# Gated cross-attention followed by a one-expert-per-token routed feed-forward layer

A Trainium2 kernel in raw Bass, and a series of changes to it. Each change is traced through the code, then its result is given.

Five engine programs in one block run the kernel, and named semaphores alone order them. A loop of `STEPS` software-pipelines 16 sequences: score halves, maxima, shifted scores, value products and the output projection each trail by a fixed lag, with three PSUM pairs reused through `home` and `ahead`. Gating runs in four groups of four sequences, after which the pool engine scatters each token's row into its expert's region of `rows_dram`. The expert stage then works through 23 tiles of 128 rows in rings of six buffers; the first 5 tiles start from `early_table`, the rest from `late_table`.

## The inputs

The reference program's inputs, by name, type and shape:

~~~text
x: float32 [16, 128, 128]
ctx_1024: float32 [16, 128, 128]
g_xattn: float32 [1]
g_ffn: float32 [1]
L0_xattn_Wq: float32 [128, 128]
L0_xattn_bq: float32 [128]
L0_xattn_Wk: float32 [128, 128]
L0_xattn_bk: float32 [128]
L0_xattn_Wv: float32 [128, 128]
L0_xattn_bv: float32 [128]
L0_xattn_Wo: float32 [128, 128]
L0_xattn_bo: float32 [128]
L0_ffn_gate_w: float32 [128, 8]
L0_ffn_gate_b: float32 [8]
L0_ffn_w1: float32 [8, 128, 512]
L0_ffn_b1: float32 [8, 512]
L0_ffn_w2: float32 [8, 512, 128]
L0_ffn_b2: float32 [8, 128]
~~~

## The kernel

This version passes the check below. Parts that the changes do not touch are left out, as marked.

~~~python
import numpy as np
import concourse.bass as bass
from concourse import mybir
from contextlib import ExitStack
SEQS, QLEN, D = 16, 128, 128
HEADS, HD = 16, 8
EXPERTS, HID = 8, 512
TOKENS = SEQS * QLEN
P = 128
CHUNK = 4
CT = CHUNK * QLEN
CHUNKS = SEQS // CHUNK
PAIRS = HEADS // 2
TERMS = 6
SLOTS = 8
HALVES = 2
ROWS = 64
RING = 2
NPART = 3
VW = HD + 1
VZ = 2 * VW
HC = HID // P
CAP = TOKENS + P
TILES = TOKENS // P + EXPERTS - 1
XW = D + EXPERTS
RW = 144
SCALE_AT, SHIFT_AT, TOKEN_AT = XW, XW + 1, XW + 2
WROW = HID + HC * D + HC
WARM = 10
EPS = 1e-5
GROUP = CHUNK
GROUPS = SEQS // GROUP
EARLY = -(-((SEQS - GROUP) * QLEN - EXPERTS * (P - 1)) // P)
LATE = TILES - EARLY
FIRST_PACK = (("wk", D), ("bk", 1), ("wq", D), ("bq", 1), ("ident", P), ("bv", 1))
VALUE_PACK = (("wv", D),)
LATE_PACK = (("wo", D), ("wog", EXPERTS), ("gate_w", EXPERTS), ("centre", P), ("wo_rows", D), ("bo_col", 1),
             ("expert_no", EXPERTS), ("region", EXPERTS), ("upto", EXPERTS * EXPERTS), ("tiles_no", TILES),
             ("token_no", SEQS), ("spare", RW))
HALF_PACK = (("identb", P), ("before", P))
ROW_PACK = (("bo", D), ("bog", EXPERTS), ("gate_b", EXPERTS), ("gates", 2))
TERM_PARTS = {"q": (0, 1, 2, 0, 1, 0), "k": (0, 0, 0, 1, 1, 2)}
def build(nc, io):
    fp32, bf16 = mybir.dt.float32, mybir.dt.bfloat16
    i32, u32 = mybir.dt.int32, mybir.dt.uint32
    ALU, ACT, AX = mybir.AluOpType, mybir.ActivationFunctionType, mybir.AxisListType
    ds = bass.ds
    rows_dram = nc.dram_tensor("rows_dram", [EXPERTS * CAP + P, RW], fp32, kind="Internal").ap()
    with ExitStack() as ctx:
        def sb(name, shape, dt=fp32):
            return ctx.enter_context(nc.sbuf_tensor(name, shape, dt))
        def sem(name):
            return ctx.enter_context(nc.semaphore(name))
# ... lines 54 to 56 left out
        def field(pack, fields, name, width=None):
            at = 0
            for n, w in fields:
                if n == name:
                    return packs[pack][:, at:at + (width or w)]
                at += w
# ... lines 63 to 104 left out
        best2 = sb("best2", [P, SEQS, 2])
        chosenb = [sb(f"chosenb{g}", [P, GROUP + 1, EXPERTS], bf16) for g in range(GROUPS)]
        earlier = [sb(f"earlier{g}", [P, EXPERTS], bf16) for g in range(GROUPS)]
        apart, lead, pickno, esum, erec, w_a, w_b, weight, place = (
            sb(n, [P, SEQS]) for n in ("apart", "lead", "pickno", "esum", "erec", "w_a", "w_b", "weight", "place"))
# ... lines 110 to 119 left out
        R = 6
        assert EARLY < R
        spaces = {n: stack[n][:, 0:3, :, :].rearrange("p c g t -> p (c g t)").bitcast(fp32) for n in "qk"}
        used = {"q": 0, "k": 0}
        def take(n, place_):
            used[place_] += n
            assert used[place_] <= spaces[place_].shape[-1]
            return spaces[place_][:, used[place_] - n:used[place_]]
# ... lines 128 to 134 left out
        pairs = [ctx.enter_context(nc.psum_tensor(f"pair{i}", [P, 2 * CT], fp32)) for i in range(3)]
        act_bank, dve_bank = (ctx.enter_context(nc.psum_tensor(f"bank{i}", [P, CT], fp32)) for i in (6, 7))
# ... lines 137 to 143 left out
        gate_x = dve_bank[:, 392:392 + CHUNK * EXPERTS]
        ranks = dve_bank[:, 424:424 + (GROUP + 1) * EXPERTS].rearrange("p (t e) -> p t e", e=EXPERTS)
        s_first, s_wv, s_row, s_half, s_late, s_b2 = (
            sem(f"{n}_loaded") for n in ("first_pack", "value_pack", "row_pack", "half_pack", "late_pack", "b2_rows"))
# ... lines 148 to 160 left out
        s_gwp, s_gwc, s_gox, s_wog = (sem(n) for n in ("gate_centred", "gwc_ready", "gate_products_ready", "wog_ready"))
        s_xgp, s_xg, s_xb = sem("x_gate_products_ready"), sem("x_gate_ready"), sem("x_plus_bias_ready")
        s_pool, s_chain = sem("pool_own_order"), sem("dve_own_order")
        s_s1, s_mx, s_nm, s_mt, s_mtc = (sem(n) for n in (
            "score_halves_ready", "maxima_halves_taken", "max_split", "max_transposed", "max_copied"))
        s_mrow = [sem(f"max_rows_stored_{u}") for u in range(4)]
        s_s2, s_exp, s_pv, s_ot, s_ott = (sem(n) for n in (
            "shifted_halves_ready", "probs_halves_ready", "pv_done", "pv_evacuated", "pv_transposed"))
        s_rs, s_norm, s_ht, s_htc, s_wo, s_x1 = (sem(n) for n in (
            "sums_inverted", "heads_normalised", "heads_transposed", "headsT_ready", "output_projected", "x1_ready"))
        s_st2, s_ag2, s_veps2, s_rstd2 = (sem(n) for n in ("x1_stats_ready", "x1_moments_ready", "x1_veps_ready", "x1_rstd_ready"))
        s_shift, s_gexp, s_oh, s_before, s_rank, s_routed = (sem(n) for n in (
            "gate_logits_shifted", "gate_exp_ready", "choice_ready", "earlier_choices_summed", "ranks_ready",
            "row_places_ready"))
        s_scat, s_scat_last = sem("first_rows_scattered"), sem("last_rows_scattered")
        s_taba, s_tabb, s_padrow, s_pad = (sem(n) for n in ("early_table_ready", "late_table_ready", "pad_rows_ready", "pads_stored"))
        s_tile = [sem(f"tile_loaded_{u}") for u in range(R)]
        s_out = [sem(f"result_stored_{u}") for u in range(R)]
        s_wexp, s_b2g, s_w1 = sem("expert_weights_loaded"), sem("b2_gated"), sem("w1_in_place")
        s_z, s_tt, s_ttc, s_up, s_ra, s_rv, s_down, s_xb2, s_res = (sem(n) for n in (
            "rows_scaled", "rows_transposed", "rowsT_ready", "hidden_ready", "relu_by_act", "relu_by_dve",
            "expert_out_ready", "rows_with_b2_ready", "result_ready"))
        class Order:
            def __init__(self, eng, s):
                self.eng, self.sem, self.n = eng, s, 0
            def after(self, ins):
                self.n += 1
                ins.then_inc(self.sem, 1)
                self.eng.wait_ge(self.sem, self.n)
        def wait(eng, s, value):
            if value > 0:
                eng.wait_ge(s, value)
        def chunk(c):
            return slice(c * CHUNK, (c + 1) * CHUNK)
        def tok(u):
            return slice(u * QLEN, (u + 1) * QLEN)
        def seq_of(n):
            return n // CHUNK, tok(n % CHUNK)
        ALL_STACK = 16 * TERMS
        LAG_MT, LAG_S2, LAG_PV, LAG_HT = 1, 2, 3, 4
        STEPS = SEQS + LAG_HT
        FRONT_K, FRONT_Q, FRONT_G = {1: 2, 4: 3}, {2: 2, 5: 3}, {3: 2, 6: 3}
        MOMENTS = {8: 0, 12: 1, 16: 2}
        CHOOSE, WEIGH, PLACE = {9: 0, 13: 1, 17: 2}, {9: 0, 13: 1, 17: 2}, {10: 0, 14: 1, 18: 2}
        def items(n):
            return [n - lag if 0 <= n - lag < SEQS else None for lag in (0, LAG_MT, LAG_S2, LAG_PV, LAG_HT)]
        def pair_uses():
            for n in range(STEPS):
                q, _, s, _, _ = items(n)
                for t in range(HALVES):
                    if s is not None:
                        yield "shifted", s, t
                    if q is not None:
                        yield "score", q, t
                if n in FRONT_K:
                    yield "k", FRONT_K[n], 0
                if n in FRONT_Q:
                    yield "q", FRONT_Q[n], 0
        uses = list(pair_uses())
        home = {use: k % 3 for k, use in enumerate(uses)}
        ahead = {use: uses[k - 3] if k >= 3 else ("start", k, 0) for k, use in enumerate(uses)}
        def front_bank(n, c):
            if c < 2:
                return bank[{"k": (0, 3), "q": (2, 5)}[n][c]]
            return bank[2 * home[n, c, 0]]
        def turned_bank(c):
            return bank[(1, 4)[c]] if c < 2 else bank[2 * home["k", c, 0] + 1]
        def value_bank(c):
            return bank[(6, 7)[c]] if c < 2 else bank[2 * home["q", c, 0] + 1]
        def group(g):
            return slice(g * GROUP, (g + 1) * GROUP)
        def pad(eng, e):
            first = eng.value_load(pad_rows[0:1, e:e + 1], min_val=0, max_val=EXPERTS * CAP)
            eng.dma_start(rows_dram[ds(first, P), :], spare).then_inc(s_pad, 16)
        def out_place(t):
            if t < EARLY - 1:
                return bank[6][:, t * D:(t + 1) * D]
            return bank[5 + (t - EARLY + 1) % 2][:, 0:D]
        PADS_SP = 5
        block = ctx.enter_context(nc.Block())
        @block.sync
        def _(sp):
            def load_x(c):
                sp.dma_start(x[:, chunk(c), 0:D], io["x"][:, chunk(c), :]).then_inc(s_xin[c], 16)
            def load_ctx(c):
                sp.dma_start(ctxT[:, c * CT:(c + 1) * CT], io["ctxT"][:, c * CT:(c + 1) * CT]).then_inc(s_cin[c], 16)
            def slots(c):
                zeros = io["zeros"].to_broadcast([2 * HD, PAIRS * CT])
                for n, slot, source in (("k", 6, io["minus"]), ("k", 7, zeros), ("q", 6, zeros), ("q", 7, zeros)):
                    sp.dma_start(stack[n][slot:P:SLOTS, c].rearrange("r g t -> r (g t)"), source).then_inc(s_slots[c], 16)
            def fill(n, c, k):
                if k == 0:
                    sp.wait_ge(s_high[n], c + 1)
                elif k == 1 and c == 0:
                    sp.wait_ge(s_mid[n], 1)
                else:
                    sp.wait_ge(s_low[n], c + 1)
                for s in range(TERMS):
                    if TERM_PARTS[n][s] == k:
                        sp.dma_start(stack[n][s:P:SLOTS, c], part[n][c % RING][:, k, :]).then_inc(s_stack[n][c], 16)
            def fill_lower(n, c):
                fill(n, c, 1)
                fill(n, c, 2)
# ... lines 264 to 297 left out
            def load_tile(t):
                first = sp.value_load(tab[0:1, TILES + t:TILES + t + 1], min_val=0, max_val=EXPERTS * CAP)
                wait(sp, s_out[t % R], 16 * (t // R))
                sp.dma_start(rows[t % R], rows_dram[ds(first, P), :]).then_inc(s_tile[t % R], 16)
            sp.wait_ge(s_taba, 1)
            sp.wait_ge(s_scat, 16 * (SEQS - GROUP))
            for t in range(EARLY):
                load_tile(t)
            sp.wait_ge(s_padrow, 1)
            for e in range(PADS_SP):
                pad(sp, e)
            sp.wait_ge(s_tabb, 1)
            sp.wait_ge(s_spare, 16)
            sp.wait_ge(s_pad, 16 * EXPERTS)
            sp.wait_ge(s_scat_last, 16 * GROUP)
            for t in range(EARLY, TILES):
                load_tile(t)
            for u in range(R):
                sp.wait_ge(s_out[u], 16 * len(range(u, TILES, R)))
        @block.gpsimd
        def _(pool):
            order = Order(pool, s_pool)
            G = nc.gpsimd
# ... lines 321 to 325 left out
            def powers(c):
                pool.wait_ge(s_veps, c + 1)
                order.after(G.tensor_tensor(rstd[:, chunk(c)], veps[:, chunk(c)], power[:, chunk(c)], ALU.pow))
                order.after(G.tensor_tensor(shift[:, chunk(c)], mv[:, chunk(c), 0], rstd[:, chunk(c)], ALU.mult))
                order.after(G.tensor_scalar(shift[:, chunk(c)], shift[:, chunk(c)], -1.0, 0.0, ALU.mult, ALU.add))
                G.tensor_tensor(std[:, chunk(c)], veps[:, chunk(c)], rstd[:, chunk(c)], ALU.mult).then_inc(s_shift1, 1)
            def normalise(c):
                wait(pool, s_xt, c - RING + 1)
                for b in range(CHUNK):
                    at = c * CHUNK + b
                    ins = G.tensor_scalar(xn[c % RING][:, b, :], x[:, at, 0:D], rstd[:, at:at + 1], shift[:, at:at + 1],
                                          ALU.mult, ALU.add)
                ins.then_inc(s_xn["pool"], 1)
            def lower_parts(n, c):
                pool.wait_ge(s_rest[n], c + 1)
                if c >= RING:
                    pool.wait_ge(s_stack[n][c - RING], ALL_STACK)
                order.after(G.tensor_copy(part[n][c % RING][:, 1, :], rest[n][c % RING][:, :]))
                G.tensor_tensor(part[n][c % RING][:, 2, :], rest[n][c % RING][:, :], part[n][c % RING][:, 1, :], ALU.subtract)\
                 .then_inc(s_low[n], 1)
            def add_bias(c):
                if c == 0:
                    pool.wait_ge(s_gates, 1)
                    pool.wait_ge(s_wog, 1)
                    order.after(G.tensor_tensor(box, box, gates[:, 0:1].to_broadcast([P, XW]), ALU.mult))
                pool.wait_ge(s_xg, c + 1)
                G.tensor_tensor(x[:, chunk(c), :], x[:, chunk(c), :], box.unsqueeze(1).to_broadcast([P, CHUNK, XW]), ALU.add)\
                 .then_inc(s_xb, 1)
            def powers2(g):
                pool.wait_ge(s_veps2, g + 1)
                G.tensor_tensor(rstd2[:, group(g)], veps2[:, group(g)], power[:, group(g)], ALU.pow).then_inc(s_rstd2, 1)
            def sum_earlier(g):
                pool.wait_ge(s_oh, g)
                ones_of = chosenb[g - 1]
                order.after(G.tensor_tensor(earlier[g][:, :], ones_of[:, 0, :], ones_of[:, 1, :], ALU.add))
                order.after(G.tensor_tensor(earlier[g][:, :], earlier[g][:, :], ones_of[:, 2, :], ALU.add))
                if g > 1:
                    order.after(G.tensor_tensor(earlier[g][:, :], earlier[g][:, :], earlier[g - 1][:, :], ALU.add))
                G.tensor_tensor(earlier[g][:, :], earlier[g][:, :], ones_of[:, 3, :], ALU.add).then_inc(s_before, 1)
            def scatter(seqs):
                for t in seqs:
                    pool.wait_ge(s_routed, t // GROUP + 1)
                    pool.indirect_dma_start(rows_dram, bass.IndirectOffsetOnAxis(ap=rowpos[:, t:t + 1], axis=0),
                                            routed[:, t, :], None).then_inc(s_scat if t < SEQS - GROUP else s_scat_last, 16)
            powers(0)
            powers(1)
            normalise(1)
            lower_parts("k", 1)
            powers(2)
            powers(3)
            lower_parts("q", 1)
            normalise(2)
            for n in range(SEQS):
                pool.wait_ge(s_mx, HALVES * (n + 1))
                wait(pool, s_mt, n - 1)
                order.after(G.tensor_copy(nmax[n % 2][:, :, 0, :], smax[n % 2][:, :, :]))
                G.tensor_tensor(nmax[n % 2][:, :, 1, :], smax[n % 2][:, :, :], nmax[n % 2][:, :, 0, :], ALU.subtract)\
                 .then_inc(s_nm, 1)
                if n == 0:
                    add_bias(0)
                elif n == 1:
                    lower_parts("k", 2)
                elif n == 2:
                    lower_parts("q", 2)
                    normalise(3)
                elif n == 3:
                    add_bias(1)
                elif n == 4:
                    lower_parts("k", 3)
                elif n == 5:
                    lower_parts("q", 3)
                elif n == 6:
                    add_bias(2)
                elif n == 7:
                    add_bias(3)
                elif n == 8:
                    powers2(0)
                elif n == 10:
                    sum_earlier(1)
                elif n == 11:
                    scatter((0, 1))
                elif n == 12:
                    powers2(1)
                    scatter((2,))
                elif n == 13:
                    scatter((3,))
                elif n == 14:
                    sum_earlier(2)
            pool.wait_ge(s_b2, 16)
            scatter((4, 5, 6))
            powers2(2)
            scatter((7,))
            G.tensor_scalar(b2g[:, :, :].rearrange("p e d -> p (e d)"), b2g[:, :, :].rearrange("p e d -> p (e d)"),
                            gates[:, 1:2], 0.0, ALU.mult, ALU.add).then_inc(s_b2g, 1)
            sum_earlier(3)
            scatter((8, 9, 10, 11))
            powers2(3)
            scatter((12, 13, 14, 15))
            for t in range(TILES):
                pool.wait_ge(s_res, t + 1)
                pool.indirect_dma_start(io["out"], bass.IndirectOffsetOnAxis(
                    ap=rows[t % R][:, TOKEN_AT:TOKEN_AT + 1].bitcast(u32), axis=0), result[t % R], None,
                    bounds_check=TOKENS - 1, oob_is_err=False).then_inc(s_out[t % R], 16)
        @block.scalar
        def _(act):
            A = nc.scalar.activation
            act.dma_start(packs["first"][:, :], io["first"]).then_inc(s_first, 16)
            act.dma_start(ctxT[:, 0:CT], io["ctxT"][:, 0:CT]).then_inc(s_cin[0], 16)
            act.wait_ge(s_ones, 1)
            A(junk[:, :], onesb[:, 0:1], ACT.Exp)
            act.dma_start(packs["value"][:, :], io["value"]).then_inc(s_wv, 16)
            act.dma_start(packs["late"][:, :], io["late"]).then_inc(s_late, 16)
            act.dma_start(packs["row"][:, :], io["row"].to_broadcast([P, packs["row"].shape[1]])).then_inc(s_row, 16)
            act.dma_start(packs["half"][:, :], io["half"]).then_inc(s_half, 16)
            act.wait_ge(s_first, 16)
            def high(n, c):
                act.wait_ge(s_proj[n], c + 1)
                if c >= RING:
                    act.wait_ge(s_stack[n][c - RING], ALL_STACK)
                A(part[n][c % RING][:, 0, :], front_bank(n, c), ACT.Identity, bias=bk if n == "k" else bq)\
                    .then_inc(s_high[n], 1)
            def middle(n):
                act.wait_ge(s_rest[n], 1)
                A(part[n][0][:, 1, :], rest[n][0][:, :], ACT.Copy).then_inc(s_mid[n], 1)
            def turn_out(c):
                act.wait_ge(s_xt, c + 1)
                wait(act, s_xg, c - RING + 1)
                A(xnT[c % RING][:, :], turned_bank(c), ACT.Copy).then_inc(s_xtc, 1)
            def values(c):
                act.wait_ge(s_v, c + 1)
                for r in range(2):
                    at = r * (VZ + VW)
                    ins = A(vall[:, chunk(c), :, at:at + HD].rearrange("p b j d -> p (b j) d"),
                            value_bank(c).rearrange("p (m r d) -> p m r d", r=2, d=HD)[:, :, r, :], ACT.Copy)
                ins.then_inc(s_vc, 1)
# ... lines 461 to 482 left out
            def exponent(s, t):
                if t == 0:
                    wait(act, s_pv, s - 1)
                act.wait_ge(s_s2, HALVES * s + t + 1)
                A(probs[s % 2][:, t].rearrange("p h g q -> p (h g q)"), pairs[home["shifted", s, t]][:, :], ACT.Exp,
                  scale=HD ** -0.5).then_inc(s_exp, 1)
            def gate_exp(g):
                act.wait_ge(s_shift, g + 1)
                A(escore[:, group(g), :], shifted[:, group(g), :], ACT.Exp).then_inc(s_gexp, 1)
            for n in range(STEPS):
# ... lines 493 to 509 left out
                if h is not None:
                    wait(act, s_wo, h)
                    A(headsT[:, :], heads_turned, ACT.Identity, bias=bv).then_inc(s_htc, 1)
                if s is not None:
# ... lines 514 to 517 left out
                if n in FRONT_Q:
                    high("q", FRONT_Q[n])
                    values(FRONT_Q[n])
                if n in CHOOSE:
                    gate_exp(CHOOSE[n])
            def copy_w1(t):
                e = act.value_load(tab[0:1, t:t + 1], min_val=0, max_val=EXPERTS - 1)
                A(w1cur[t % R], wexp[:, ds(e, 1), HC * D:WROW].rearrange("p a w -> p (a w)"), ACT.Copy).then_inc(s_w1, 1)
            def scale_rows(t):
                act.wait_ge(s_tile[t % R], 16 * (t // R + 1))
                wait(act, s_tt, t - R + 1)
                A(scaled[t % R], rows[t % R][:, 0:D], ACT.Identity, bias=rows[t % R][:, SHIFT_AT:SHIFT_AT + 1],
                  scale=rows[t % R][:, SCALE_AT:SCALE_AT + 1]).then_inc(s_z, 1)
            def turn_rows(t):
                act.wait_ge(s_tt, t + 1)
                wait(act, s_up, t - R + 1)
                A(rowsT[t % R], bank[0][:, 0:P], ACT.Copy).then_inc(s_ttc, 1)
            def relu(t):
                act.wait_ge(s_up, t + 1)
                wait(act, s_down, t - R + 1)
                for c in range(HC if t < EARLY else HC - 1):
                    ins = A(hidT[t % R][:, c, :], bank[1 + t % 2][:, c * P:(c + 1) * P], ACT.Relu,
# ... lines 540 to 558 left out
        def _(dve):
            order = Order(dve, s_chain)
            V = nc.vector
# ... lines 562 to 576 left out
            def take_rest(n, c):
                dve.wait_ge(s_high[n], c + 1)
                wait(dve, s_low[n], c - RING + 1)
                V.scalar_tensor_tensor(out=rest[n][c % RING][:, :], in0=front_bank(n, c), scalar=bk if n == "k" else bq,
                                       in1=part[n][c % RING][:, 0, :], op0=ALU.add, op1=ALU.subtract).then_inc(s_rest[n], 1)
            def low_part(n):
                dve.wait_ge(s_mid[n], 1)
                V.tensor_tensor(part[n][0][:, 2, :], rest[n][0][:, :], part[n][0][:, 1, :], ALU.subtract).then_inc(s_low[n], 1)
            def x_gate(c, where):
                V.tensor_tensor(x[:, chunk(c), D:XW], where.rearrange("p (t e) -> p t e", e=EXPERTS),
                                std[:, chunk(c)].unsqueeze(2).to_broadcast([P, CHUNK, EXPERTS]), ALU.mult).then_inc(s_xg, 1)
# ... lines 588 to 621 left out
            def moments(j):
                dve.wait_ge(s_x1, j + 1)
                V.bn_stats(stats2[:, j, :], routed[:, j, 0:D]).then_inc(s_st2, 1)
            def gather_moments(j):
                dve.wait_ge(s_st2, j + 1)
                V.bn_aggr(mv2[:, j, :], stats2[:, j, :]).then_inc(s_ag2, 1)
            def second_veps(g):
                dve.wait_ge(s_ag2, GROUP * (g + 1))
                V.tensor_scalar(veps2[:, group(g)], mv2[:, group(g), 1], EPS, None, ALU.add).then_inc(s_veps2, 1)
            GE = [P, GROUP, EXPERTS]
            def wide(a):
                return a.unsqueeze(2).to_broadcast(GE)
            def all_rows(a):
                return a.unsqueeze(1).to_broadcast(GE)
            def choose(g):
                of = group(g)
                dve.wait_ge(s_rstd2, g + 1)
                order.after(V.tensor_tensor(logit[:, of, :], routed[:, of, D:XW], wide(rstd2[:, of]), ALU.mult))
                order.after(V.tensor_tensor(logit[:, of, :], logit[:, of, :], all_rows(gate_b), ALU.add))
                for t in range(g * GROUP, (g + 1) * GROUP):
                    ins = V.max(top[:, t, :], logit[:, t, :])
                order.after(ins)
                V.tensor_tensor(shifted[:, of, :], top[:, of, :], top[:, of, 0:1].to_broadcast(GE), ALU.subtract)\
                 .then_inc(s_shift, 1)
                for t in range(g * GROUP, (g + 1) * GROUP):
                    ins = V.max_index(found[:, t, :], top[:, t, :], logit[:, t, :])
                order.after(ins)
                order.after(V.tensor_copy(best2[:, of, :], found[:, of, 0:2]))
                order.after(V.tensor_tensor(apart[:, of], best2[:, of, 1], best2[:, of, 0], ALU.subtract))
            def weigh(g):
                of = group(g)
                dve.wait_ge(s_gexp, g + 1)
                order.after(V.scalar_tensor_tensor(out=lead[:, of], in0=escore[:, of, 1], scalar=0.0, in1=apart[:, of],
                                                   op0=ALU.is_gt, op1=ALU.mult))
                order.after(V.scalar_tensor_tensor(out=pickno[:, of], in0=lead[:, of], scalar=0.0, in1=best2[:, of, 0],
                                                   op0=ALU.max, op1=ALU.add))
                V.tensor_tensor(chosenb[g][:, 0:GROUP, :], all_rows(expert_no), wide(pickno[:, of]), ALU.is_equal)\
                 .then_inc(s_oh, 1)
                V.reduce_sum(esum[:, of], escore[:, of, :], axis=AX.X)
                V.scalar_tensor_tensor(out=w_a[:, of], in0=lead[:, of], scalar=0.0, in1=escore[:, of, 1],
                                       op0=ALU.is_gt, op1=ALU.mult)
                order.after(V.scalar_tensor_tensor(out=w_b[:, of], in0=lead[:, of], scalar=0.0, in1=escore[:, of, 0],
                                                   op0=ALU.is_le, op1=ALU.mult))
                V.reciprocal(erec[:, of], esum[:, of])
                order.after(V.tensor_tensor(weight[:, of], w_a[:, of], w_b[:, of], ALU.add))
                order.after(V.tensor_tensor(weight[:, of], weight[:, of], erec[:, of], ALU.mult))
                order.after(V.tensor_tensor(routed[:, of, SCALE_AT], weight[:, of], rstd2[:, of], ALU.mult))
                V.scalar_tensor_tensor(out=routed[:, of, SHIFT_AT], in0=mv2[:, of, 0], scalar=-1.0, in1=routed[:, of, SCALE_AT],
                                       op0=ALU.mult, op1=ALU.mult)
            def to_places(g):
                of = group(g)
                order.after(V.tensor_tensor(hit[:, of, :], ranks[:, 0:GROUP, :], all_rows(region), ALU.add))
                if g == GROUPS - 1:
                    V.tensor_tensor(pad_rows[:, :], region[0:1, :], ranks[0:1, GROUP, :], ALU.add).then_inc(s_padrow, 1)
                if g >= GROUPS - 2:
                    V.tensor_scalar(count_i[:, :], ranks[:, GROUP, :], float(P - 1 if g == GROUPS - 1 else 0), None, ALU.add)
                order.after(V.tensor_tensor(hit[:, of, :], hit[:, of, :], chosenb[g][:, 0:GROUP, :], ALU.mult))
                order.after(V.reduce_sum(place[:, of], hit[:, of, :], axis=AX.X))
                V.tensor_copy(rowpos[:, of], place[:, of]).then_inc(s_routed, 1)
# ... lines 681 to 691 left out
            def early_table():
                order.after(V.tensor_scalar(count_i[:, :], count_i[:, :], 7, None, ALU.arith_shift_right))
                order.after(V.tensor_copy(full[:, :], count_i[:, :]))
                order.after(V.tensor_scalar(adjust[:, :], full[:, :], -float(P), float(CAP), ALU.mult, ALU.add))
                past_ends(EARLY, full[:, :])
                V.tensor_scalar(tab[:, 0:EARLY], tile_e[0:1, 0:EARLY], float(EXPERTS - 1), None, ALU.min)
                V.scalar_tensor_tensor(out=tab[:, TILES:TILES + EARLY], in0=tiles_no[0:1, 0:EARLY], scalar=float(P),
                                       in1=tile_r[0:1, 0:EARLY], op0=ALU.mult, op1=ALU.add).then_inc(s_taba, 1)
                order.after(V.tensor_tensor(behind[:, :], full[:, :], ends[:, :], ALU.subtract))
                order.after(V.tensor_scalar(behind[:, :], behind[:, :], float(EARLY), 0.0, ALU.add, ALU.max))
                order.after(V.tensor_tensor(done[:, 0:EXPERTS], behind[:, :], full[:, :], ALU.min))
                order.after(V.tensor_tensor(behind[:, :], done[:, 1:EXPERTS + 1], done[:, 0:EXPERTS], ALU.subtract))
                V.tensor_scalar(first_at[:, :], done[:, 0:1], float(P), None, ALU.mult)
            def late_table():
                order.after(V.tensor_scalar(count_i[:, :], count_i[:, :], 7, None, ALU.arith_shift_right))
                order.after(V.tensor_copy(left[:, :], count_i[:, :]))
                order.after(V.tensor_tensor(left[:, :], left[:, :], done[:, 0:EXPERTS], ALU.subtract))
                order.after(V.tensor_tensor(adjust[:, :], behind[:, :], left[:, :], ALU.subtract))
                order.after(V.tensor_scalar(adjust[:, :], adjust[:, :], float(P), float(CAP), ALU.mult, ALU.add))
                past_ends(LATE, left[:, :])
                order.after(V.tensor_scalar(tile_at[:, :], tiles_no[:, 0:LATE], float(P), first_at[:, 0:1], ALU.mult, ALU.add))
                order.after(V.tensor_tensor(tile_r[:, :], tile_at[:, :], tile_r[:, :], ALU.add))
                V.tensor_scalar(tab[:, EARLY:TILES], tile_e[0:1, :], float(EXPERTS - 1), None, ALU.min)
                V.tensor_scalar(tab[:, TILES + EARLY:2 * TILES], tile_r[0:1, :], float(EXPERTS * CAP), None, ALU.min)\
                 .then_inc(s_tabb, 1)
            for n in range(STEPS):
                q, m, s, v, h = items(n)
                j = n - LAG_HT - 1
                if n in CHOOSE:
                    choose(CHOOSE[n])
                if 0 <= j < SEQS:
                    moments(j)
                if q is not None:
                    maxima(q, 0)
                if 0 <= j < SEQS:
                    gather_moments(j)
                if q is not None:
                    maxima(q, 1)
                if n in MOMENTS:
                    second_veps(MOMENTS[n])
                if n in FRONT_K:
                    take_rest("k", FRONT_K[n])
                if n in FRONT_Q:
                    take_rest("q", FRONT_Q[n])
                if v is not None:
                    dve.wait_ge(s_ott, v + 1)
                if h is not None:
                    dve.wait_ge(s_wo, h + 1)
                if n in FRONT_G:
                    dve.wait_ge(s_xgp, FRONT_G[n] - 1)
                if n in PLACE:
                    dve.wait_ge(s_rank, PLACE[n] + 1)
                if v is not None:
                    V.reciprocal(rsum[:, :, :], turned[:, :, :, HD]).then_inc(s_rs, 1)
                    dve.wait_ge(s_rs, v + 1)
                    wait(dve, s_ht, v)
                    V.tensor_tensor(heads_out[:, :, :, :], turned[:, :, :, 0:HD],
                                    rsum[:, :, :].unsqueeze(3).to_broadcast([P, PAIRS, 2, HD]), ALU.mult).then_inc(s_norm, 1)
                if h is not None:
                    dve.wait_ge(s_xb, h // CHUNK + 1)
                    V.scalar_tensor_tensor(out=routed[:, h, 0:XW], in0=projected, scalar=gates[:, 0:1], in1=x[:, h, :],
                                           op0=ALU.mult, op1=ALU.add).then_inc(s_x1, 1)
                if n in FRONT_G:
                    x_gate(FRONT_G[n], gate_x)
                if n in WEIGH:
                    weigh(WEIGH[n])
                if n in PLACE:
                    to_places(PLACE[n])
            moments(SEQS - 1)
            gather_moments(SEQS - 1)
            second_veps(GROUPS - 1)
            early_table()
            choose(GROUPS - 1)
            weigh(GROUPS - 1)
            dve.wait_ge(s_rank, GROUPS)
            to_places(GROUPS - 1)
            late_table()
            def copy_w1(t):
                e = dve.value_load(tab[0:1, t:t + 1], min_val=0, max_val=EXPERTS - 1)
                wait(dve, s_up, t - R + 1)
                wait(dve, s_ra, t - R + 1)
                V.tensor_copy(w1cur[t % R], wexp[:, ds(e, 1), HC * D:WROW].rearrange("p a w -> p (a w)")).then_inc(s_w1, 1)
            def add_b2(t):
                e = dve.value_load(tab[0:1, t:t + 1], min_val=0, max_val=EXPERTS - 1)
                dve.wait_ge(s_tile[t % R], 16 * (t // R + 1))
                wait(dve, s_out[t % R], 16 * (t // R))
                V.tensor_tensor(result[t % R], rows[t % R][:, 0:D], b2g[:, ds(e, 1), :].rearrange("p a d -> p (a d)"), ALU.add)\
                 .then_inc(s_xb2, 1)
            def relu(t):
                dve.wait_ge(s_up, t + 1)
                dve.wait_ge(s_w1, t + 1)
                c = HC - 1
                V.tensor_scalar(hidT[t % R][:, c, :], bank[3 + t % 2][:, 0:P], w1cur[t % R][:, HID + c:HID + c + 1], 0.0,
                                ALU.add, ALU.max).then_inc(s_rv, 1)
            def add_out(t):
                dve.wait_ge(s_down, max(t + 1, EARLY - 1))
                dve.wait_ge(s_xb2, t + 1)
                V.scalar_tensor_tensor(out=result[t % R], in0=out_place(t), scalar=gates[:, 1:2], in1=result[t % R],
                                       op0=ALU.mult, op1=ALU.add).then_inc(s_res, 1)
            dve.wait_ge(s_tabb, 1)
            dve.wait_ge(s_b2g, 1)
            dve.wait_ge(s_w1, EARLY)
            copy_w1(EARLY)
            for t in range(EARLY):
                add_b2(t)
            for t in range(EARLY):
                add_out(t)
            for t in range(EARLY, TILES + 2):
                if t + 1 < TILES:
                    copy_w1(t + 1)
                if t < TILES:
                    add_b2(t)
                if EARLY <= t - 1 < TILES:
                    relu(t - 1)
                if EARLY <= t - 2 < TILES:
                    add_out(t - 2)
        @block.tensor
        def _(pe):
            M, T = nc.tensor.matmul, nc.tensor.transpose
            def project_k(c):
                pe.wait_ge(s_cin[c], 16)
                M(front_bank("k", c), wk, ctxT[:, c * CT:(c + 1) * CT], start=True, stop=True).then_inc(s_proj["k"], 1)
            def turn_x(c):
                for t in range(CHUNK):
                    ins = T(turned_bank(c)[:, t * P:(t + 1) * P], xn[c % RING][:, t, :], ident)
                ins.then_inc(s_xt, 1)
            def project_q(c):
                pe.wait_ge(s_xtc, c + 1)
                M(front_bank("q", c), wq, xnT[c % RING][:, :], start=True, stop=True).then_inc(s_proj["q"], 1)
            def project_v(c):
                for b in range(CHUNK):
                    at = c * CHUNK + b
                    ins = M(value_bank(c)[:, b * D:(b + 1) * D], ctxT[:, at * QLEN:(at + 1) * QLEN], wv, start=True, stop=True)
                ins.then_inc(s_v, 1)
            def gate_of_x(c, where):
                for b in range(CHUNK):
                    ins = M(where[:, b * EXPERTS:(b + 1) * EXPERTS], xnT[c % RING][:, tok(b)], gate_w, start=True, stop=True)
                return ins
# ... lines 830 to 853 left out
            def rows64(hp):
                return slice(ROWS * hp, ROWS * (hp + 1))
            def pair_free(use):
                kind, k, t = ahead[use]
                if kind == "score":
                    pe.wait_ge(s_mx, HALVES * k + t + 1)
                elif kind == "shifted":
                    pe.wait_ge(s_exp, HALVES * k + t + 1)
                elif kind == "k":
                    pe.wait_ge(s_rest["k"], k + 1)
                    pe.wait_ge(s_xtc, k + 1)
                elif kind == "q":
                    pe.wait_ge(s_rest["q"], k + 1)
                    pe.wait_ge(s_vc, k + 1)
                elif k == 0:
                    pe.wait_ge(s_xg, 2)
                elif k == 1:
                    pe.wait_ge(s_rest["q"], 1)
                    pe.wait_ge(s_rest["k"], 2)
                else:
                    pe.wait_ge(s_rest["q"], 2)
            def scores(q, t):
                c, u = seq_of(q)
                if q % CHUNK == 0 and t == 0:
                    for n in "kq":
                        pe.wait_ge(s_stack[n][c], ALL_STACK)
                    pe.wait_ge(s_slots[c], 64 if c else 16)
                pair_free(("score", q, t))
                out = pairs[home["score", q, t]]
# ... lines 883 to 898 left out
            def rank(g):
# ... lines 900 to 904 left out
                for b in range(GROUP):
                    ins = M(ranks[:, b + 1:, :], onesb[:, :], chosenb[g][:, b:b + 1, :].to_broadcast([P, GROUP - b, EXPERTS]),
                            start=False, stop=b == GROUP - 1)
                ins.then_inc(s_rank, 1)
            for n in range(STEPS):
                q, m, s, v, h = items(n)
# ... lines 911 to 914 left out
                if m is not None or v is not None or h is not None:
                    if n == LAG_MT:
                        pe.wait_ge(s_azero, 1)
                    wait(pe, s_ot, min(n - LAG_PV, SEQS))
                    wait(pe, s_mtc, min(n - LAG_MT, SEQS))
                    wait(pe, s_htc, n - LAG_HT)
                if v is not None:
                    pe.wait_ge(s_exp, HALVES * (v + 1))
# ... lines 923 to 950 left out
                if v is not None or h is not None or n in FRONT_G or n in PLACE:
                    pe.wait_ge(s_vc, 2)
                    wait(pe, s_norm, min(n - LAG_PV, SEQS))
                    wait(pe, s_x1, n - LAG_HT)
                    wait(pe, s_xg, len([k for k in FRONT_G if k < n]) + 2)
                    wait(pe, s_routed, len([k for k in PLACE if k < n]))
                if v is not None:
                    pe.wait_ge(s_ot, v + 1)
# ... lines 959 to 961 left out
                if h is not None:
                    pe.wait_ge(s_htc, h + 1)
                    M(projected, headsT[:, :], wox, start=True, stop=True).then_inc(s_wo, 1)
                if n in FRONT_G:
                    gate_of_x(FRONT_G[n], gate_x).then_inc(s_xgp, 1)
                if n in PLACE:
                    rank(PLACE[n])
            pe.wait_ge(s_x1, SEQS)
            pe.wait_ge(s_routed, GROUPS - 1)
            rank(GROUPS - 1)
            pe.wait_ge(s_wexp, 16 * EXPERTS)
            def turn_rows(t):
                pe.wait_ge(s_z, t + 1)
                wait(pe, s_ttc, t)
                T(bank[0][:, 0:P], scaled[t % R], ident).then_inc(s_tt, 1)
            def up(t):
                pe.wait_ge(s_ttc, t + 1)
                pe.wait_ge(s_w1, t + 1)
                wait(pe, s_ra, t - 1)
                wait(pe, s_rv, t - 1 - EARLY)
                for c in range(HC):
                    out = bank[1 + t % 2][:, c * P:(c + 1) * P] if t < EARLY or c < HC - 1 else bank[3 + t % 2][:, 0:P]
                    ins = M(out, w1cur[t % R][:, c * P:(c + 1) * P], rowsT[t % R], start=True, stop=True)
                ins.then_inc(s_up, 1)
            def down(t):
                e = pe.value_load(tab[0:1, t:t + 1], min_val=0, max_val=EXPERTS - 1)
                if t >= EARLY:
                    pe.wait_ge(s_res, t - 1)
                    pe.wait_ge(s_rv, t - EARLY + 1)
                pe.wait_ge(s_ra, t + 1)
                for c in range(HC):
                    ins = M(out_place(t), hidT[t % R][:, c, :], wexp[:, ds(e, 1), c * D:(c + 1) * D].rearrange("p a d -> p (a d)"),
                            start=c == 0, stop=c == HC - 1)
                ins.then_inc(s_down, 1)
            for t in range(TILES + 2):
                if t == EARLY:
                    pe.wait_ge(s_tabb, 1)
                if t < TILES:
                    turn_rows(t)
# ... lines 1001 to 1004 left out
def kernel(x, ctx_1024, g_xattn, g_ffn, L0_xattn_Wq, L0_xattn_bq, L0_xattn_Wk, L0_xattn_bk, L0_xattn_Wv, L0_xattn_bv,
# ... lines 1006 to 1013 left out
    def by_parity(w):
        return w.reshape(PAIRS, 2, HD, -1).transpose(1, 2, 0, 3).reshape(D, -1)
# ... lines 1016 to 1020 left out
    values = {
# ... lines 1022 to 1028 left out
        "expert_no": np.tile(e.astype(f), (P, 1)), "region": np.tile((e * CAP).astype(f), (P, 1)),
        "upto": np.tile((e[None, :] <= e[:, None]).astype(f).reshape(1, -1), (P, 1)),
        "tiles_no": np.tile(np.arange(TILES, dtype=f), (P, 1)),
# ... lines 1032 to 1044 left out
    for name, v in arrays.items():
        v = np.ascontiguousarray(v)
        feed[f"in_{name}"] = v
        io[name] = nc.dram_tensor(f"in_{name}", v.shape, mybir.dt.from_np(v.dtype), kind="ExternalInput").ap()
    io["out"] = nc.dram_tensor("out", [TOKENS, D], mybir.dt.float32, kind="ExternalOutput").ap()
# ... lines 1050 to 1053 left out
~~~

## The check

Each version is built for the chip and then run in the instruction-level simulator with its race detector on. The run must end, and the outputs must be finite and agree with the reference within bounds. A version can fail by a data race (a PSUM bank conflict among them), a semaphore race, a deadlock, NaN or inf, wrong values, a read of memory that it has not written, or a refusal by the build. The simulator fills memory that was never written with NaN and refuses most reads of bytes that still belong to an earlier tile.

## Change 1, to the kernel above

~~~diff
--- before.py
+++ after.py
@@ -197,11 +197,11 @@
         def seq_of(n):
             return n // CHUNK, tok(n % CHUNK)
         ALL_STACK = 16 * TERMS
-        LAG_MT, LAG_S2, LAG_PV, LAG_HT = 1, 2, 3, 4
+        LAG_MT, LAG_S2, LAG_PV, LAG_HT = 1, 3, 4, 5
         STEPS = SEQS + LAG_HT
         FRONT_K, FRONT_Q, FRONT_G = {1: 2, 4: 3}, {2: 2, 5: 3}, {3: 2, 6: 3}
-        MOMENTS = {8: 0, 12: 1, 16: 2}
-        CHOOSE, WEIGH, PLACE = {9: 0, 13: 1, 17: 2}, {9: 0, 13: 1, 17: 2}, {10: 0, 14: 1, 18: 2}
+        MOMENTS = {9: 0, 13: 1, 17: 2}
+        CHOOSE, WEIGH, PLACE = {10: 0, 14: 1, 18: 2}, {10: 0, 14: 1, 18: 2}, {11: 0, 15: 1, 19: 2}
         def items(n):
             return [n - lag if 0 <= n - lag < SEQS else None for lag in (0, LAG_MT, LAG_S2, LAG_PV, LAG_HT)]
         def pair_uses():
@@ -398,18 +398,18 @@
                     add_bias(2)
                 elif n == 7:
                     add_bias(3)
-                elif n == 8:
+                elif n == 9:
                     powers2(0)
-                elif n == 10:
+                elif n == 11:
                     sum_earlier(1)
-                elif n == 11:
+                elif n == 12:
                     scatter((0, 1))
-                elif n == 12:
+                elif n == 13:
                     powers2(1)
                     scatter((2,))
-                elif n == 13:
+                elif n == 14:
                     scatter((3,))
-                elif n == 14:
+                elif n == 15:
                     sum_earlier(2)
             pool.wait_ge(s_b2, 16)
             scatter((4, 5, 6))
@@ -784,7 +784,7 @@
                 V.tensor_scalar(hidT[t % R][:, c, :], bank[3 + t % 2][:, 0:P], w1cur[t % R][:, HID + c:HID + c + 1], 0.0,
                                 ALU.add, ALU.max).then_inc(s_rv, 1)
             def add_out(t):
-                dve.wait_ge(s_down, max(t + 1, EARLY - 1))
+                dve.wait_ge(s_down, t + 1)
                 dve.wait_ge(s_xb2, t + 1)
                 V.scalar_tensor_tensor(out=result[t % R], in0=out_place(t), scalar=gates[:, 1:2], in1=result[t % R],
                                        op0=ALU.mult, op1=ALU.add).then_inc(s_res, 1)
~~~

The change lengthens LAG_S2, LAG_PV and LAG_HT by one step, moves the gating steps of the vector and pool engines one step later, and makes add_out wait for s_down at t + 1. Two things are to be checked: whether each pair bank is free when its reordered use begins, and whether no matmul of down writes bank[6] while add_out reads it.

`home` and `ahead` are built from `uses`, and `uses` from `items(n)`, so the new lags derive both afresh. From step 7 to step 15 the order is shifted(n-3, 0), score(n, 0), shifted(n-3, 1), score(n, 1). Three places before score(n, 0) stands shifted(n-4, 1), and `pair_free` asks for `s_exp` at 2(n-4)+2. Three places before shifted(n-3, 0) stands score(n-1, 0), drained at `s_mx` 2(n-1)+1. The pair banks are free at their uses.

`EARLY` is 5, so `out_place` puts tiles 0 to 3 into four 128-column slices of `bank[6]`. Each `down(t)` raises `s_down` by one. Its wait on `s_res` stands under `if t >= EARLY:`, so down(1) to down(3) wait for no read by the vector engine.

With `dve.wait_ge(s_down, t + 1)`, add_out(0) can start once down(0) is complete. It reads `bank[6][:, 0:128]` while down(1) writes columns 128 to 255 of the same bank on the same 128 partitions. Disjoint columns do not separate the two engines, and no wait orders them: a data race.

Verdict: it fails with a data race.

Result: the version failed with a data race.

~~~text
PsumBankConflict: PSUM bank conflict (core 0): DVE READ(bank6) and the earlier PE WRITE(bank6) both use PSUM bank 6, partitions 0-31, and nothing orders them: the earlier instruction is PE instruction #962 and engine DVE is only synchronized with PE instructions through #955. Two engines may not access one 2048-byte PSUM bank within the same 32-partition quadrant at the same time, reads included and whether or not their bytes overlap (here partitions 0-127 on PE and 0-127 on DVE): the bank is one single-ported RAM per partition and the hardware does not arbitrate. On trn2 the NEFF runs to completion and NRT reports TRAINIUM_NC_ERROR_TYPE_PSUM_COLLISION (NRT_EXEC_COMPLETED_WITH_ERR, code 1004), a colliding read can return corrupted data and a colliding Activation or DVE write is mostly dropped; measured for every pairing of a PE write, an Activation read or write and a DVE read or write in one block, clean across quadrants and across banks. Order the two with a semaphore wait, or put them on different banks. (neuron-cc's scheduler fences such pairs, in a pass concourse does not run; Tile serializes the accesses to each PSUM bank.)
[cut]
~~~

## Change 2, to the kernel above

~~~diff
--- before.py
+++ after.py
@@ -197,11 +197,11 @@
         def seq_of(n):
             return n // CHUNK, tok(n % CHUNK)
         ALL_STACK = 16 * TERMS
-        LAG_MT, LAG_S2, LAG_PV, LAG_HT = 1, 2, 3, 4
+        LAG_MT, LAG_S2, LAG_PV, LAG_HT = 1, 3, 4, 5
         STEPS = SEQS + LAG_HT
         FRONT_K, FRONT_Q, FRONT_G = {1: 2, 4: 3}, {2: 2, 5: 3}, {3: 2, 6: 3}
-        MOMENTS = {8: 0, 12: 1, 16: 2}
-        CHOOSE, WEIGH, PLACE = {9: 0, 13: 1, 17: 2}, {9: 0, 13: 1, 17: 2}, {10: 0, 14: 1, 18: 2}
+        MOMENTS = {9: 0, 13: 1, 17: 2}
+        CHOOSE, WEIGH, PLACE = {10: 0, 14: 1, 18: 2}, {10: 0, 14: 1, 18: 2}, {11: 0, 15: 1, 19: 2}
         def items(n):
             return [n - lag if 0 <= n - lag < SEQS else None for lag in (0, LAG_MT, LAG_S2, LAG_PV, LAG_HT)]
         def pair_uses():
@@ -398,18 +398,18 @@
                     add_bias(2)
                 elif n == 7:
                     add_bias(3)
-                elif n == 8:
+                elif n == 9:
                     powers2(0)
-                elif n == 10:
+                elif n == 11:
                     sum_earlier(1)
-                elif n == 11:
+                elif n == 12:
                     scatter((0, 1))
-                elif n == 12:
+                elif n == 13:
                     powers2(1)
                     scatter((2,))
-                elif n == 13:
+                elif n == 14:
                     scatter((3,))
-                elif n == 14:
+                elif n == 15:
                     sum_earlier(2)
             pool.wait_ge(s_b2, 16)
             scatter((4, 5, 6))
@@ -748,10 +748,12 @@
                     V.tensor_tensor(heads_out[:, :, :, :], turned[:, :, :, 0:HD],
                                     rsum[:, :, :].unsqueeze(3).to_broadcast([P, PAIRS, 2, HD]), ALU.mult).then_inc(s_norm, 1)
                 if h is not None:
+                    dve.wait_ge(s_wo, h + 1)
                     dve.wait_ge(s_xb, h // CHUNK + 1)
                     V.scalar_tensor_tensor(out=routed[:, h, 0:XW], in0=projected, scalar=gates[:, 0:1], in1=x[:, h, :],
                                            op0=ALU.mult, op1=ALU.add).then_inc(s_x1, 1)
                 if n in FRONT_G:
+                    dve.wait_ge(s_xgp, FRONT_G[n] - 1)
                     x_gate(FRONT_G[n], gate_x)
                 if n in WEIGH:
                     weigh(WEIGH[n])
~~~

The change lengthens LAG_S2, LAG_PV and LAG_HT by one step, moves the gating steps one step later, and adds waits on s_wo and s_xgp before their consumers. Two things are to be checked: whether pair_free, through home and ahead, guards every pair bank in the new order, and whether the pool's wait on s_veps2 in powers2 is always met without a cycle.

`ahead` names the use three places earlier in `uses`, which is the last one in the same pair because `home` is `k % 3`. Both follow the new lags through `items(n)`. From step 7 to step 15, score(n, 0) follows shifted(n-4, 1), and `pair_free` waits for `s_exp` at 2(n-4)+2, raised by the activation that read that pair. shifted(n-3, 0) follows score(n-1, 0), released at `s_mx` 2(n-1)+1. The "k" and "q" uses are released by `s_rest` together with `s_xtc` or `s_vc`, one count for each bank of the pair. Every reuse has its reader's count.

`powers2(0)` stands in pool iteration 9, after `s_mx` at 20. The vector engine's step 9 issues maxima(9, 1) and then `second_veps(0)`. There j is 9-5-1 = 3, so `s_ag2` reaches the 4 it needs. Step 9 needs no split later than the one for m = 8, done one iteration earlier, and `choose(0)` asks for `s_rstd2` in step 10. powers2(1) and second_veps(1) meet likewise at 13. powers2(2) and powers2(3) stand after the pool's loop, when every split has been issued. No cycle closes, and the added waits repeat values already awaited higher in the step.

Verdict: it passes the check.

Result: the version passed the check.

## Change 3, on top of change 2

~~~diff
--- before.py
+++ after.py
@@ -398,18 +398,18 @@
                     add_bias(2)
                 elif n == 7:
                     add_bias(3)
-                elif n == 9:
+                elif n == 8:
                     powers2(0)
+                elif n == 10:
+                    sum_earlier(1)
                 elif n == 11:
-                    sum_earlier(1)
+                    scatter((0, 1))
                 elif n == 12:
-                    scatter((0, 1))
-                elif n == 13:
                     powers2(1)
                     scatter((2,))
+                elif n == 13:
+                    scatter((3,))
                 elif n == 14:
-                    scatter((3,))
-                elif n == 15:
                     sum_earlier(2)
             pool.wait_ge(s_b2, 16)
             scatter((4, 5, 6))
@@ -748,12 +748,10 @@
                     V.tensor_tensor(heads_out[:, :, :, :], turned[:, :, :, 0:HD],
                                     rsum[:, :, :].unsqueeze(3).to_broadcast([P, PAIRS, 2, HD]), ALU.mult).then_inc(s_norm, 1)
                 if h is not None:
-                    dve.wait_ge(s_wo, h + 1)
                     dve.wait_ge(s_xb, h // CHUNK + 1)
                     V.scalar_tensor_tensor(out=routed[:, h, 0:XW], in0=projected, scalar=gates[:, 0:1], in1=x[:, h, :],
                                            op0=ALU.mult, op1=ALU.add).then_inc(s_x1, 1)
                 if n in FRONT_G:
-                    dve.wait_ge(s_xgp, FRONT_G[n] - 1)
                     x_gate(FRONT_G[n], gate_x)
                 if n in WEIGH:
                     weigh(WEIGH[n])
~~~

The change moves the pool's powers2, sum_earlier and scatter calls one step earlier and removes the waits on s_wo and s_xgp placed directly before their consumers. Two things are to be checked: whether the vector engine can reach second_veps while the pool waits on s_veps2 in powers2, and whether projected and gate_x are still read only after s_wo and s_xgp are reached.

`powers2(0)` now stands in pool iteration 8 and waits for `s_veps2` at 1. `second_veps(0)` raises it in vector step 9, where j is 9-5-1 = 3 and `s_ag2` reaches 4. Iteration 8 has issued its `nmax` split before that wait, and step 9 has m = 8, so it needs no later split. `choose(0)`, which needs `s_rstd2`, comes in step 10. powers2(1) in iteration 12 meets second_veps(1) in step 13 with m = 12. sum_earlier(1) in iteration 10 waits for weigh(0) of step 10, and scatter((0, 1)) in iteration 11 for to_places(0) of step 11. Each of these iterations has also issued its split first, so the vector engine always reaches the increment.

`projected` and `gate_x` are read near the end of a step. Higher in the same step, under the same conditions, stand `dve.wait_ge(s_wo, h + 1)` and `dve.wait_ge(s_xgp, FRONT_G[n] - 1)`. Both counts are raised by the matmuls themselves, and the vector engine passes both waits before it issues either reader. The removed lines repeated those values, so the order stays.

Verdict: it passes the check.

Result: the version passed the check.

## Change 4, to the kernel above

~~~diff
--- before.py
+++ after.py
@@ -752,6 +752,7 @@
                     V.scalar_tensor_tensor(out=routed[:, h, 0:XW], in0=projected, scalar=gates[:, 0:1], in1=x[:, h, :],
                                            op0=ALU.mult, op1=ALU.add).then_inc(s_x1, 1)
                 if n in FRONT_G:
+                    dve.wait_ge(s_xgp, FRONT_G[n] - 1)
                     x_gate(FRONT_G[n], gate_x)
                 if n in WEIGH:
                     weigh(WEIGH[n])
@@ -763,7 +764,6 @@
             early_table()
             choose(GROUPS - 1)
             weigh(GROUPS - 1)
-            dve.wait_ge(s_rank, GROUPS)
             to_places(GROUPS - 1)
             late_table()
             def copy_w1(t):
~~~

The change adds a wait on s_xgp directly before x_gate and removes the wait on s_rank before the last to_places. Two things are to be checked: whether s_xgp reaches FRONT_G[n] - 1 before x_gate without a cycle, and whether to_places(GROUPS - 1) reads ranks only after the last matmul of rank(GROUPS - 1) has completed.

`FRONT_G` is `{3: 2, 6: 3}`, so the added wait asks for `s_xgp` at 1 in step 3 and at 2 in step 6. The tensor engine's `gate_of_x(FRONT_G[n], gate_x).then_inc(s_xgp, 1)` gives these counts in the same steps. The vector engine already waits for the same value higher up in the step, before the reciprocal of `turned`. When the added line is reached its count is present, so it closes no cycle.

`ranks` is columns 424 to 463 of `dve_bank`. `rank(GROUPS - 1)` issues four matmuls into `ranks[:, b + 1:, :]`, and the last raises `s_rank` to 4. The highest value the vector engine now awaits is `PLACE[n] + 1` = 3, in step 18.

After the wait on `s_gexp` in `weigh(3)`, only the engine's own `s_chain` waits remain before `to_places(3)` reads `ranks[:, 0:GROUP, :]`. That read of columns 424 to 455 can meet the last matmul's write of columns 456 to 463: one bank, the same partitions, two engines, no order. The earlier matmuls even write columns that are read. This is a data race.

Verdict: it fails with a data race.

Result: the version failed with a data race.

~~~text
PsumBankConflict: PSUM bank conflict (core 0): DVE READ(bank7) and the earlier PE WRITE(bank7) both use PSUM bank 7, partitions 0-31, and nothing orders them: the earlier instruction is PE instruction #940 and engine DVE is only synchronized with PE instructions through #934. Two engines may not access one 2048-byte PSUM bank within the same 32-partition quadrant at the same time, reads included and whether or not their bytes overlap (here partitions 0-127 on PE and 0-127 on DVE): the bank is one single-ported RAM per partition and the hardware does not arbitrate. On trn2 the NEFF runs to completion and NRT reports TRAINIUM_NC_ERROR_TYPE_PSUM_COLLISION (NRT_EXEC_COMPLETED_WITH_ERR, code 1004), a colliding read can return corrupted data and a colliding Activation or DVE write is mostly dropped; measured for every pairing of a PE write, an Activation read or write and a DVE read or write in one block, clean across quadrants and across banks. Order the two with a semaphore wait, or put them on different banks. (neuron-cc's scheduler fences such pairs, in a pass concourse does not run; Tile serializes the accesses to each PSUM bank.)
[cut]
~~~

## Change 5, to the kernel above

~~~diff
--- before.py
+++ after.py
@@ -788,7 +788,6 @@
                 dve.wait_ge(s_xb2, t + 1)
                 V.scalar_tensor_tensor(out=result[t % R], in0=out_place(t), scalar=gates[:, 1:2], in1=result[t % R],
                                        op0=ALU.mult, op1=ALU.add).then_inc(s_res, 1)
-            dve.wait_ge(s_tabb, 1)
             dve.wait_ge(s_b2g, 1)
             dve.wait_ge(s_w1, EARLY)
             copy_w1(EARLY)
~~~

The change removes the vector engine's wait on s_tabb between late_table and the expert loop. Two things are to be checked: whether the value_load in copy_w1(EARLY) reads tab only after late_table's write to that entry has completed, and whether the value_loads in add_b2 for tiles below EARLY are ordered after early_table's writes to tab.

`late_table` writes `tab[:, EARLY:TILES]` with a `V.tensor_scalar` that carries no increment; the next and last instruction raises `s_tabb`. Between it and `copy_w1(EARLY)` the vector engine now waits only for `s_b2g`, raised by the pool, and for `s_w1` at 5, raised for the five early tiles. Neither count is raised by a writer of the late entries.

`copy_w1(EARLY)` then issues `dve.value_load(tab[0:1, t:t + 1]` with t = 5, the first entry of that write. Program order on one engine is not enough here: the Trainium skill's page "VectorE: DVE Perf Modes" states that the pipeline flush does not make a same-engine read after a write safe, and that AWS's compiler treats one as needing a semaphore. The load may take the entry before the write has landed. This is a data race on `tab`, and the loaded expert number selects the weights.

`early_table` writes `tab[:, 0:EARLY]` before a row of `order.after` calls. Each waits on `s_chain` for a later instruction of the same first-in, first-out queue, so the loads of `add_b2` for tiles 0 to 4 are ordered. The race lies at entry 5.

Verdict: it fails with a data race.

Result: the version failed with a data race.

~~~text
RaceCondition: Single-core race (core 0)
READ(tab) without proper synchronization with prior op WRITE(tab) which is DVE instruction #325, but this READ is only synchronized with DVE instructions through #324.
Prior Instruction I-2270 : DVE TensorScalarPtr wait:S[dve_own_order]>=94 out=[dt.int32@tab_set+5:[[46, 1], [1, 18]]] in=[dt.float32@tile_e_set:[[18, 1], [1, 18]], 7] op0=AluOpType.min reverse0=False op1=AluOpType.bypass reverse1=False apply_transpose=False is_tensor_scalar_addr=False is_scalar_tensor_tensor=False is_tensor_tensor_scan=False negate_second_output=False 
Current Instruction I-2275 : DVE TensorLoad wait:S[w1_in_place]>=5 out=[R[DVE_tmp_load_tab_2274]] in=[dt.int32@tab_set+5:[[46, 1], [1, 1]]] 
~~~

## Change 6, to the kernel above

~~~diff
--- before.py
+++ after.py
@@ -784,7 +784,7 @@
                 V.tensor_scalar(hidT[t % R][:, c, :], bank[3 + t % 2][:, 0:P], w1cur[t % R][:, HID + c:HID + c + 1], 0.0,
                                 ALU.add, ALU.max).then_inc(s_rv, 1)
             def add_out(t):
-                dve.wait_ge(s_down, max(t + 1, EARLY - 1))
+                dve.wait_ge(s_down, t + 1)
                 dve.wait_ge(s_xb2, t + 1)
                 V.scalar_tensor_tensor(out=result[t % R], in0=out_place(t), scalar=gates[:, 1:2], in1=result[t % R],
                                        op0=ALU.mult, op1=ALU.add).then_inc(s_res, 1)
~~~

The change makes add_out(t) wait for s_down at t + 1 for every tile, in place of the larger of t + 1 and EARLY - 1. Two things are to be checked: whether s_down at t + 1 covers every matmul into out_place(t), and whether no matmul of down for a later tile writes bank[6] while add_out reads it.

`HC` is 4, so `down(t)` issues four accumulating matmuls into `out_place(t)`, and the last one raises `s_down` by one. Matmuls complete in program order, so `s_down` at t + 1 covers all four for tile t. The data that add_out(t) wants is complete.

`EARLY` is 5, and `out_place` gives tiles 0 to 3 the four 128-column slices of `bank[6]`. In `down` the wait `pe.wait_ge(s_res, t - 1)` stands under `if t >= EARLY:`. down(1), down(2) and down(3) therefore wait for `s_ra` but for no result of the vector engine. Only from tile 5 on does `s_res` protect the bank.

add_out(0) now passes at `s_down` 1 and reads `bank[6][:, 0:128]`. down(1) is free to write `bank[6][:, 128:256]` at that time, on the same 128 partitions. By the Trainium skill's page "PSUM — Partial Sum Buffer", two engines collide on one bank and quadrant even at disjoint columns. Nothing orders the read against the write, so this is a data race on bank 6.

Verdict: it fails with a data race.

Result: the version failed with a data race.

~~~text
PsumBankConflict: PSUM bank conflict (core 0): DVE READ(bank6) and the earlier PE WRITE(bank6) both use PSUM bank 6, partitions 0-31, and nothing orders them: the earlier instruction is PE instruction #964 and engine DVE is only synchronized with PE instructions through #955. Two engines may not access one 2048-byte PSUM bank within the same 32-partition quadrant at the same time, reads included and whether or not their bytes overlap (here partitions 0-127 on PE and 0-127 on DVE): the bank is one single-ported RAM per partition and the hardware does not arbitrate. On trn2 the NEFF runs to completion and NRT reports TRAINIUM_NC_ERROR_TYPE_PSUM_COLLISION (NRT_EXEC_COMPLETED_WITH_ERR, code 1004), a colliding read can return corrupted data and a colliding Activation or DVE write is mostly dropped; measured for every pairing of a PE write, an Activation read or write and a DVE read or write in one block, clean across quadrants and across banks. Order the two with a semaphore wait, or put them on different banks. (neuron-cc's scheduler fences such pairs, in a pass concourse does not run; Tile serializes the accesses to each PSUM bank.)
[cut]
~~~

## Change 7, to the kernel above

~~~diff
--- before.py
+++ after.py
@@ -366,7 +366,7 @@
                 for t in seqs:
                     pool.wait_ge(s_routed, t // GROUP + 1)
                     pool.indirect_dma_start(rows_dram, bass.IndirectOffsetOnAxis(ap=rowpos[:, t:t + 1], axis=0),
-                                            routed[:, t, :], None).then_inc(s_scat if t < SEQS - GROUP else s_scat_last, 16)
+                                            routed[:, t, :], None).then_inc(s_scat, 16)
             powers(0)
             powers(1)
             normalise(1)
~~~

The change makes every DMA that scatter issues increment s_scat, including those of the last group, which incremented s_scat_last. Two things are to be checked: whether s_scat at 16 * (SEQS - GROUP) still means that all scatters of the earlier groups have landed, and whether the sync engine's wait for s_scat_last at 16 * GROUP can be met.

`SEQS` is 16 and `GROUP` is 4, so the sync engine waits for `s_scat` at 16 * 12 = 192 before it loads the early tiles. Sequences 0 to 11 supply exactly 192. Sequences 12 to 15 now add 64 more to the same semaphore. The pool issues them after `s_routed` at 4, which the vector engine raises; no printed wait holds the pool until the sync engine has passed 192, nor until the earlier scatters have landed.

The Trainium skill's page "DMA: Bandwidth & Descriptors" says that each of 16 engines posts its own +1, so a later DMA can fill the count of an earlier one. The value 192 can include part of the scatter for sequence 12 while a row of sequences 0 to 11 is still in flight. This is a semaphore race on `s_scat`.

A second fault follows: no printed line raises `s_scat_last` any more, so `sp.wait_ge(s_scat_last, 16 * GROUP)` cannot reach 64. That deadlock shows only when every engine is parked. The scatter for sequence 12 needs nothing from that wait and increments first, so the race is met first.

Verdict: it fails with a semaphore race.

Result: the version failed with a semaphore race.

~~~text
SemaphoreRace: Pool (I-866) increments semaphore 192:first_rows_scattered from 192 to 208 and is not ordered after SP (I-192)'s wait for it >= 192, which can be met by Pool (I-774) (incremented it to 16), Pool (I-778) (incremented it to 32), Pool (I-789) (incremented it to 48), Pool (I-798) (incremented it to 64), Pool (I-821) (incremented it to 80), Pool (I-825) (incremented it to 96), Pool (I-829) (incremented it to 112), Pool (I-835) (incremented it to 128), Pool (I-848) (incremented it to 144), Pool (I-852) (incremented it to 160), Pool (I-856) (incremented it to 176), Pool (I-860) (incremented it to 192) and also by Pool (I-778) (incremented it to 32), Pool (I-789) (incremented it to 48), Pool (I-798) (incremented it to 64), Pool (I-821) (incremented it to 80), Pool (I-825) (incremented it to 96), Pool (I-829) (incremented it to 112), Pool (I-835) (incremented it to 128), Pool (I-848) (incremented it to 144), Pool (I-852) (incremented it to 160), Pool (I-856) (incremented it to 176), Pool (I-860) (incremented it to 192) and this update: on hardware the wait may pass after either.
~~~
